# A change to a kernel

A Trainium2 kernel in Tile for eight cores. Each change is traced through the code before it is run; then its result is given, and at the end why.

## The inputs

From the reference program:

~~~python
kernel_name = 'mk_adaln_d1_jaxref_r8_2682d9'
_drawn_inputs = setup_float32
def setup_float32(seed: int=0):
    np.random.seed(seed)
    _w = jnp.asarray
    def _L0_attn_setup():
        import jax, jax.numpy as jnp
        import numpy as np
        DIM_IN, DIM_K, DIM_V, NH = (128, 128, 128, 16)
        DK, DV = (DIM_K // NH, DIM_V // NH)
        key = jax.random.key(0)
        kx, kq, kk, kv = jax.random.split(key, 4)
        x = jax.random.normal(kx, (4, 256, DIM_IN), dtype=jnp.float32)
        Wq = jax.random.normal(kq, (DIM_K, DIM_IN), dtype=jnp.float32) / np.sqrt(DIM_IN)
        Wk = jax.random.normal(kk, (DK, DIM_IN), dtype=jnp.float32) / np.sqrt(DIM_IN)
        Wv = jax.random.normal(kv, (DV, DIM_IN), dtype=jnp.float32) / np.sqrt(DIM_IN)
        return {'x': x, 'Wq': Wq, 'Wk': Wk, 'Wv': Wv}
    _L0_attn_in = _L0_attn_setup()
    def _L0_ffn_setup():
        import jax, jax.numpy as jnp
        import numpy as np
        TOP_K = 2
        key = jax.random.key(0)
        ks = jax.random.split(key, 6)
        B, T, H, E, F = (2, 256, 128, 8, 512)
        s = 0.02
        return {'hidden_states': jax.random.normal(ks[0], (B, T, H), dtype=jnp.float32), 'router_w': jax.random.normal(ks[1], (E, H), dtype=jnp.float32) * s, 'w1': jax.random.normal(ks[2], (E, F, H), dtype=jnp.float32) * s, 'b1': jax.random.normal(ks[3], (E, F), dtype=jnp.float32) * s, 'w2': jax.random.normal(ks[4], (E, H, F), dtype=jnp.float32) * s, 'b2': jax.random.normal(ks[5], (E, H), dtype=jnp.float32) * s}
    _L0_ffn_in = _L0_ffn_setup()
    _L0_c = _w((lambda *s: np.random.randn(*s).astype(np.float32) * 0.05)(8, 128))
    _L0_wmod = _w((lambda *s: np.random.randn(*s).astype(np.float32) * 0.05)(128, 6 * 128) * 128 ** (-0.5))
    _d = {'L0_attn_x': _L0_attn_in['x'], 'L0_attn_Wq': _L0_attn_in['Wq'], 'L0_attn_Wk': _L0_attn_in['Wk'], 'L0_attn_Wv': _L0_attn_in['Wv'], 'L0_ffn_router_w': _L0_ffn_in['router_w'], 'L0_ffn_w1': _L0_ffn_in['w1'], 'L0_ffn_b1': _L0_ffn_in['b1'], 'L0_ffn_w2': _L0_ffn_in['w2'], 'L0_ffn_b2': _L0_ffn_in['b2'], 'L0_c': _L0_c, 'L0_wmod': _L0_wmod}
    _x0 = _d['L0_attn_x']
    _d['L0_attn_x'] = jax.random.normal(jax.random.fold_in(jax.random.key(0), 1), (8, 512, 128), dtype=_x0.dtype)
    del _x0
    return _d
def setup_float32(seed=0):
    import zlib
    import numpy as np
    out = dict(_drawn_inputs(seed))
    spreads = {}
    factors = {'L0_ffn_router_w': 6.366,
     'L0_ffn_w1': 6.052,
     'L0_ffn_b1': 8.0,
     'L0_ffn_w2': 5.951,
     'L0_ffn_b2': 8.0}
    for name, (base, spread) in spreads.items():
        noise = np.random.default_rng([zlib.crc32(name.encode()), seed]).standard_normal(out[name].shape)
        drawn = base * np.exp(spread * noise) if base else spread * noise
        out[name] = jnp.asarray(drawn.astype(out[name].dtype))
    for name, factor in factors.items():
        out[name] = (out[name] * factor).astype(out[name].dtype)
    return out
def setup_inputs():
    return {k: jnp.asarray(v).astype(jnp.bfloat16) for k, v in setup_float32(0).items()}
~~~

## The kernel

This version passes the check below.

~~~python
import dataclasses
from contextlib import ExitStack
from concourse import mybir
import concourse.bass as bass
from concourse.masks import make_identity
from concourse.replica_groups import get_cc_xor_peer_info
AF = mybir.ActivationFunctionType
ALU = mybir.AluOpType
BF = mybir.dt.bfloat16
F32 = mybir.dt.float32
I32 = mybir.dt.int32
U32 = mybir.dt.uint32
SCALE = 8.0 ** -0.5
EPS = 1e-5
BOUND = 70.0
GU = 6
def input_shard_spec():
    cores = ("core_a", "core_b", "hbm")
    return {"L0_attn_x": (cores, None, None), "L0_c": (cores, None)}
def kernel(tc, ins, outs):
    nc = tc.nc
    out = outs[0]
    with (
        tc.tile_pool(name="const", bufs=1) as cp,
        tc.tile_pool(name="work", bufs=1) as wp,
        tc.tile_pool(name="pp", bufs=6) as pp,
        tc.tile_pool(name="dp", bufs=1, space=bass.MemoryType.DRAM) as dp,
        tc.tile_pool(name="ps_av", bufs=1, space=bass.MemoryType.PSUM) as ps_av,
        tc.tile_pool(name="ps_mm", bufs=1, space=bass.MemoryType.PSUM) as ps_mm,
    ):
        def mm_tile():
            return ps_mm.tile([128, 512], F32, name="mm")
        def av_tile():
            return ps_av.tile([128, 512], F32, name="av")
        sc_stack = ExitStack()
        ps_sc = sc_stack.enter_context(tc.tile_pool(name="ps_sc", bufs=3, space=bass.MemoryType.PSUM))
        def sc_tile():
            return ps_sc.tile([128, 1024], F32, name="sc")
        def body(stack):
            nc.scalar.preload_act_table_set("natural_log_exp_and_others")
            xt = cp.tile([128, 4, 128], BF, name="xt")
            x_d = ins["L0_attn_x"][0]
            nc.sync.dma_start(out=xt[:, 0:2, :], in_=x_d[0:256, :].rearrange("(p t) d -> p t d", t=2))
            c_col = cp.tile([128, 1], BF, name="c_col")
            nc.sync.dma_start(out=c_col[:], in_=ins["L0_c"][0:1, :].rearrange("o p -> p o"))
            wmod = cp.tile([128, 768], BF, name="wmod")
            nc.sync.dma_start(out=wmod[:], in_=ins["L0_wmod"][:, :])
            nc.sync.dma_start(out=xt[:, 2:4, :], in_=x_d[256:512, :].rearrange("(t p) d -> p t d", t=2))
            wk = cp.tile([8, 128], BF, name="wk")
            nc.sync.dma_start(out=wk[:], in_=ins["L0_attn_Wk"][:, :])
            wq = cp.tile([128, 128], BF, name="wq")
            nc.sync.dma_start(out=wq[:], in_=ins["L0_attn_Wq"][:, :])
            wv = cp.tile([8, 128], BF, name="wv")
            nc.sync.dma_start(out=wv[:], in_=ins["L0_attn_Wv"][:, :])
            rw = cp.tile([8, 128], BF, name="rw")
            nc.sync.dma_start(out=rw[:], in_=ins["L0_ffn_router_w"][:, :])
            b2n = cp.tile([8, 128], BF, name="b2n")
            nc.sync.dma_start(out=b2n[:], in_=ins["L0_ffn_b2"][:, :])
            w1t0 = cp.tile([128, 8, 512], BF, name="w1t0")
            w2t0 = cp.tile([128, 4, 8, 128], BF, name="w2t0")
            b1z = cp.tile([128, 8, 512], BF, name="b1z")
            ident = cp.tile([128, 128], BF, name="ident")
            make_identity(nc, ident[:])
            wqT = cp.tile([128, 152], BF, name="wqT")
            nc.gpsimd.memset(wqT[:, 128:152], 0.0)
            wkT = cp.tile([128, 128], BF, name="wkT")
            nc.gpsimd.memset(wkT[:], 0.0)
            vz = cp.tile([128, 4, 48], BF, name="vz")
            nc.gpsimd.memset(vz[:], 0.0)
            nc.gpsimd.memset(vz[:, :, 24:25], 1.0)
            epsc = cp.tile([128, 1], F32, name="epsc")
            nc.gpsimd.memset(epsc[:], EPS)
            identf = cp.tile([128, 128], F32, name="identf")
            nc.gpsimd.tensor_copy(identf[:], ident[:])
            mhalf = cp.tile([128, 2], F32, name="mhalf")
            nc.gpsimd.memset(mhalf[:], -0.5)
            iot = cp.tile([128, 8], F32, name="iot")
            nc.gpsimd.iota(iot[:], pattern=[[1, 8]], base=0, channel_multiplier=0, allow_small_or_imprecise_dtypes=True)
            pidx = cp.tile([128, 1], I32, name="pidx")
            nc.gpsimd.iota(pidx[:], pattern=[[1, 1]], base=0, channel_multiplier=1)
            econ = cp.tile([128, 128], F32, name="econ")
            nc.gpsimd.affine_select(econ[:], identf[:], pattern=[[0, 128]], compare_op=ALU.not_equal, fill=-1.0, base=-127, channel_multiplier=1)
            nc.gpsimd.memset(econ[:, 127:128], 0.0)
            onesf = cp.tile([128, 128], F32, name="onesf")
            nc.gpsimd.memset(onesf[:], 1.0)
            xn2f = [wp.tile([128, 2, 128], F32, name=f"xn2f{h}") for h in range(2)]
            wb = [wp.tile([128, 2, 128], BF, name=f"wb{h}") for h in range(2)]
            for h in range(2):
                nc.gpsimd.memset(xn2f[h][:, :, 127:128], 1.0)
                nc.gpsimd.memset(wb[h][:], 0.0)
            ones16 = cp.tile([128, 17], F32, name="ones16")
            nc.gpsimd.memset(ones16[:], 1.0)
            nc.gpsimd.affine_select(ones16[:, 0:16], ones16[:, 0:16], pattern=[[-8, 16]], compare_op=ALU.is_ge, fill=0.0, base=0, channel_multiplier=1)
            nc.gpsimd.affine_select(ones16[:, 0:16], ones16[:, 0:16], pattern=[[8, 16]], compare_op=ALU.is_ge, fill=0.0, base=7, channel_multiplier=-1)
            b2r = cp.tile([128, 128], BF, name="b2r")
            nc.gpsimd.memset(b2r[:], 0.0)
            nc.gpsimd.memset(b1z[:].rearrange("p e f -> p (e f)").bitcast(F32), 0.0)
            w1r = ins["L0_ffn_w1"].rearrange("e f z -> (e f) z")
            w1o = w1t0[:].rearrange("p e f -> p (e f)").unsqueeze(1)
            for i in range(2):
                nc.sync.dma_start_transpose(out=w1o[:, :, 2048 * i:2048 * i + 2048], in_=w1r[2048 * i:2048 * i + 2048, :])
            w2r = ins["L0_ffn_w2"].rearrange("e h f -> (e h) f")
            w2o = w2t0[:].rearrange("p t e h -> p t (e h)")
            for i in range(2):
                nc.sync.dma_start_transpose(out=w2o[:, :, 512 * i:512 * i + 512], in_=w2r[512 * i:512 * i + 512, :])
            nc.sync.dma_start(out=b1z[127:128, :, :], in_=ins["L0_ffn_b1"].rearrange("(o e) f -> o e f", o=1))
            wg16 = cp.tile([128, 2, 128], BF, name="wg16")
            for a in range(2):
                base = wmod[:, 256 + 16 * a:256 + 16 * a + 128]
                nc.gpsimd.tensor_copy(
                    wg16[:, a, :].rearrange("p (g h d) -> p g h d", g=4, h=2),
                    dataclasses.replace(base, ap=[base.ap[0], [32, 4], [8, 2], [1, 16]]))
            mv = wp.tile([128, 4, 2], F32, name="mv1")
            rs1 = wp.tile([128, 4], F32, name="rs1")
            lnv = wp.tile([128, 4], F32, name="lnv")
            xn = wp.tile([128, 4, 128], BF, name="xn")
            hT = wp.tile([128, 512], BF, name="hT")
            kT = wp.tile([128, 512], BF, name="kT")
            qT = [wp.tile([128, 512], BF, name=f"qT{j}") for j in range(4)]
            def stats(t):
                st = wp.tile([128, 6], F32, name=f"st1{t}")
                nc.vector.bn_stats(st[:], xt[:, t, :])
                return st
            def rstd(a):
                s = slice(2 * a, 2 * a + 2)
                nc.scalar.activation(lnv[:, s], mv[:, s, 1], AF.Ln, bias=epsc[:])
                nc.scalar.activation(rs1[:, s], lnv[:, s], AF.Exp, scale=-0.5)
            def norm(t):
                nc.vector.tensor_scalar(xn[:, t, :], xt[:, t, :], mv[:, t, 0:1], rs1[:, t:t + 1], op0=ALU.subtract, op1=ALU.mult)
            def spin(o, n):
                nc.tensor.matmul(o[:, 0:n], lhsT=warm[:, 0:128], rhs=warm[:, 0:n], start=True, stop=True)
            def proj(o, w, half):
                nc.tensor.matmul(o, lhsT=w, rhs=hT[:, 256 * half:256 * half + 256], start=True, stop=True)
            def wqv(j):
                return wqT[:, 8 * j:8 * j + 128]
            with tc.manual_schedule(engines={mybir.EngineType.DVE}):
                warm = cp.tile([128, 512], BF, name="warm")
                nc.vector.memset(warm[:], 0.0)
                pj = sc_tile()
                for i in range(14):
                    spin(pj[:], 256)
                st = [stats(t) for t in range(2)]
                nc_ = wp.tile([128, 1], F32, name="nc_")
                nc.vector.tensor_scalar(nc_[:], c_col[:], -1.0, 80.0, op0=ALU.mult, op1=ALU.min)
                for t in range(2):
                    nc.vector.bn_aggr(mv[:, t, :], st[t][:])
                ec = wp.tile([128, 1], F32, name="ec")
                nc.scalar.activation(ec[:], nc_[:], AF.Exp)
                rstd(0)
                ec1 = wp.tile([128, 1], F32, name="ec1")
                nc.vector.tensor_scalar(ec1[:], ec[:], 1.0, None, op0=ALU.add)
                rc = wp.tile([128, 1], F32, name="rc")
                nc.vector.reciprocal(rc[:], ec1[:])
                sc = wp.tile([128, 1], BF, name="sc")
                nc.vector.tensor_tensor(sc[:], rc[:], c_col[:], op=ALU.mult)
                for t in range(2):
                    norm(t)
                pm, pw = mm_tile(), av_tile()
                pwb = pw[:].bitcast(BF)
                for i in range(2):
                    nc.tensor.matmul(pm[:, i:i + 1], lhsT=wmod[:, 128 * i:128 * i + 128], rhs=sc[:], start=True, stop=True)
                sa = cp.tile([128, 1], F32, name="sa")
                ca1 = cp.tile([128, 1], F32, name="ca1")
                nc.vector.tensor_scalar(ca1[:], pm[:, 1:2], 1.0, None, op0=ALU.add)
                nc.vector.tensor_copy(sa[:], pm[:, 0:1])
                pt = [sc_tile(), sc_tile()]
                def xpose(a):
                    ptb = pt[a][:].bitcast(BF)
                    for k in range(2):
                        nc.tensor.transpose(ptb[:, 128 * k:128 * k + 128], xn[:, 2 * a + k, :], ident[:])
                def modul(a):
                    ptb = pt[a][:].bitcast(BF)
                    nc.vector.tensor_scalar(hT[:, 256 * a:256 * a + 256], ptb[:, 0:256], ca1[:], sa[:], op0=ALU.mult, op1=ALU.add)
                spin(pt[0][:], 256)
                xpose(0)
                nc.tensor.transpose(pwb[:, 128:136], wk[:], ident[0:8, 0:8])
                nc.tensor.transpose(pwb[:, 0:128], wq[:], ident[:])
                nc.scalar.copy(
                    wkT[:].rearrange("p (g d) -> p g d", g=4)[:, :, 0:8],
                    pwb[:, 128:136].unsqueeze(1).to_broadcast([128, 4, 8]),
                )
                nc.scalar.copy(wqT[:, 0:128], pwb[:, 0:128])
                st = [stats(t) for t in (2, 3)]
                modul(0)
                for t in range(2):
                    nc.vector.bn_aggr(mv[:, 2 + t, :], st[t][:])
                rstd(1)
                pk, pq = mm_tile(), av_tile()
                for i in range(2):
                    spin(pt[1][:], 256)
                proj(pk[:, 0:256], wkT[:], 0)
                proj(pq[:, 0:256], wqv(0), 0)
                for i in range(4):
                    spin(pt[1][:], 256)
                nc.vector.tensor_copy(kT[:, 0:256], pk[:, 0:256])
                nc.scalar.copy(qT[0][:, 0:256], pq[:, 0:256])
                for t in range(2):
                    norm(2 + t)
            pexp = {}
            def scores(u, into=None):
                half, j, ktp = u // 8, (u % 8) // 2, u % 2
                tl = [sc_tile(), sc_tile()]
                for k in range(2):
                    kt = 2 * ktp + k
                    for g in range(4):
                        gp, gi = divmod(g, 2)
                        nc.tensor.matmul(
                            tl[gp][:, 512 * gi + 256 * k:512 * gi + 256 * k + 256],
                            lhsT=kT[32 * g:32 * g + 32, 128 * kt:128 * kt + 128],
                            rhs=qT[j][32 * g:32 * g + 32, 256 * half:256 * half + 256],
                            start=True, stop=True,
                        )
                ps = []
                for gp in range(2):
                    p = into[gp] if into else pp.tile([128, 1024], BF, name="p")
                    nc.scalar.activation(p[:], tl[gp][:], AF.Exp, scale=SCALE)
                    ps.append(p)
                pexp[u] = ps
            def av(u, pav):
                j, ktp = (u % 8) // 2, u % 2
                a, hh = divmod(j, 2)
                ps = pexp.pop(u)
                for k in range(2):
                    kt = 2 * ktp + k
                    for g in range(4):
                        gp, gi = divmod(g, 2)
                        nc.tensor.matmul(
                            pav[32 * g:32 * g + 32, 256 * a:256 * a + 256],
                            lhsT=vz[:, kt, 16 - 16 * hh:48 - 16 * hh],
                            rhs=ps[gp][:, 512 * gi + 256 * k:512 * gi + 256 * k + 256],
                            start=(hh == 0 and kt == 0), stop=(hh == 1 and kt == 3),
                            skip_group_check=True,
                            tile_position=(0, 32 * g),
                        )
            def t_flag():
                ab = wp.tile([128, 2], F32, name="ab")
                sq = wp.tile([128, 2], F32, name="sq")
                for i, t in enumerate((qT[0], kT)):
                    nc.vector.tensor_reduce(ab[:, i:i + 1], t[:], axis=mybir.AxisListType.X, op=ALU.max, apply_absolute_value=True)
                nc.vector.tensor_tensor(sq[:], ab[:], ab[:], op=ALU.mult)
                p = mm_tile()
                spin(p, 512)
                nc.tensor.matmul(p[0:1, 0:16], lhsT=sq[:, 0:1], rhs=ones16[:, 0:16], start=True, stop=True)
                nc.tensor.matmul(p[0:1, 16:17], lhsT=sq[:, 1:2], rhs=ones16[:, 16:17], start=True, stop=True)
                qk = wp.tile([1, 2], F32, name="qk")
                nc.vector.tensor_reduce(qk[:, 0:1], p[0:1, 0:16], axis=mybir.AxisListType.X, op=ALU.max)
                nc.vector.tensor_scalar(qk[:, 1:2], p[0:1, 16:17], 0.25, qk[:, 0:1], op0=ALU.mult, op1=ALU.mult)
                unsafe = wp.tile([1, 1], I32, name="unsafe")
                nc.vector.tensor_scalar(unsafe[:], qk[:, 1:2], (BOUND / SCALE) ** 2, 0.0, op0=ALU.is_le, op1=ALU.is_equal)
                engs = [mybir.EngineType.PE, mybir.EngineType.Activation, mybir.EngineType.DVE]
                return nc.values_load(unsafe[0:1, 0:1], engines=engs, min_val=0, max_val=1)
            def true_max():
                pm5 = wp.tile([128, 1], I32, name="pm5")
                nc.vector.tensor_scalar(pm5[:], pidx[:], 31, None, op0=ALU.bitwise_and)
                low = wp.tile([128, 1], F32, name="low")
                nc.vector.tensor_scalar(low[:], pm5[:], 8, None, op0=ALU.is_lt)
                one8 = wp.tile([128, 1], F32, name="one8")
                nc.vector.tensor_scalar(one8[:], pm5[:], 8, None, op0=ALU.is_equal)
                nm = wp.tile([128, 128], BF, name="nm")
                nc.vector.memset(nm[:], 0.0)
                for j in range(4):
                    for t in range(4):
                        for gp in range(2):
                            s_ = sc_tile()
                            for gi in range(2):
                                r = slice(64 * gp + 32 * gi, 64 * gp + 32 * gi + 32)
                                nc.tensor.matmul(s_[:, 512 * gi:512 * gi + 512], lhsT=qT[j][r, 128 * t:128 * t + 128], rhs=kT[r, :], start=True, stop=True)
                            rm = wp.tile([128, 2], F32, name="rm")
                            nc.vector.tensor_reduce(rm[:], s_[:].rearrange("p (a b) -> p a b", a=2), axis=mybir.AxisListType.X, op=ALU.max)
                            for gi in range(2):
                                c_ = 64 * gp + 32 * gi + 8
                                nc.vector.tensor_scalar(nm[:, c_:c_ + 1], rm[:, gi:gi + 1], -1.0, None, op0=ALU.mult)
                        pt_ = mm_tile()
                        ptb = pt_[:].bitcast(BF)[:, 0:128]
                        nc.tensor.transpose(ptb, nm[:], ident[:])
                        q_ = qT[j][:, 128 * t:128 * t + 128]
                        nc.vector.scalar_tensor_tensor(q_, q_, low[:], ptb, op0=ALU.mult, op1=ALU.add)
                nc.vector.tensor_scalar(kT[:], kT[:], one8[:], None, op0=ALU.add)
            def guard(flag, u, pav):
                with tc.If(flag > 0):
                    true_max()
                    for i in range(u + 2):
                        if i < u:
                            scores(i)
                            av(i, pav)
                        else:
                            scores(i, pexp[i])
            gate16 = cp.tile([128, 2], F32, name="gate16")
            gbc = cp.tile([128, 1], F32, name="gbc")
            cb1 = cp.tile([128, 1], F32, name="cb1")
            sb_ = cp.tile([128, 1], F32, name="sb_")
            qb = cp.tile([128, 128], BF, name="qb")
            qf = cp.tile([128, 128], F32, name="qf")
            dgb = cp.tile([128, 128], F32, name="dgb")
            gbB = cp.tile([128, 128], F32, name="gbB")
            rwT = cp.tile([128, 8], F32, name="rwT")
            rwQ = cp.tile([128, 8], F32, name="rwQ")
            w1T = cp.tile([128, 8, 512], BF, name="w1T")
            w2T = cp.tile([128, 8, 4, 128], BF, name="w2T")
            def t_k1q1():
                p = mm_tile()
                proj(p[:, 0:256], wkT[:], 1)
                pw2 = av_tile()
                nc.tensor.transpose(pw2[:].bitcast(BF)[:, 0:8], wv[:], ident[0:8, 0:8])
                proj(pw2[:, 256:512], wqv(1), 0)
                nc.vector.tensor_copy(kT[:, 256:512], p[:, 0:256])
                nc.vector.tensor_copy(wvT[:], pw2[:].bitcast(BF)[:, 0:8])
                nc.vector.tensor_copy(qT[1][:, 0:256], pw2[:, 256:512])
            wvT = cp.tile([128, 8], BF, name="wvT")
            def t_vq2():
                p = mm_tile()
                spin(p, 256)
                spin(p, 256)
                for kt in range(4):
                    nc.tensor.matmul(p[:, 8 * kt:8 * kt + 8], lhsT=hT[:, 128 * kt:128 * kt + 128], rhs=wvT[:], start=True, stop=True)
                proj(p[:, 256:512], wqv(2), 0)
                nc.vector.tensor_copy(vz[:, :, 16:24], p[:, 0:32].rearrange("p (k d) -> p k d", k=4))
                nc.vector.tensor_copy(qT[2][:, 0:256], p[:, 256:512])
            def t_q3mod():
                p = mm_tile()
                spin(p, 512)
                spin(p, 256)
                proj(p[:, 0:256], wqv(3), 0)
                pb = p[:].bitcast(BF)
                nc.tensor.transpose(pb[:, 512:520], rw[:], ident[0:8, 0:8])
                for a in range(2):
                    nc.tensor.matmul(p[:, 384 + a:385 + a], lhsT=wg16[:, a, :], rhs=sc[:], start=True, stop=True)
                for o, i in ((2, 5), (3, 3), (4, 4)):
                    nc.tensor.matmul(p[:, 384 + o:385 + o], lhsT=wmod[:, 128 * i:128 * i + 128], rhs=sc[:], start=True, stop=True)
                nc.vector.tensor_copy(qT[3][:, 0:256], p[:, 0:256])
                nc.vector.tensor_copy(rwT[:], pb[:, 512:520])
                p = p[:, 384:389]
                md = wp.tile([128, 5], F32, name="md")
                nc.vector.tensor_copy(md[:], p[:, 0:5])
                nc.vector.tensor_scalar(cb1[:], md[:, 4:5], 1.0, None, op0=ALU.add)
                g3 = md[:, 0:3]
                sgn = wp.tile([128, 3], F32, name="sgn")
                nc.vector.tensor_scalar(sgn[:], g3, 0.0, 2.0, op0=ALU.is_ge, op1=ALU.mult)
                ngm = wp.tile([128, 3], F32, name="ngm")
                nc.vector.tensor_scalar(ngm[:], g3, -1.0, 0.25, op0=ALU.mult, op1=ALU.max)
                mag = wp.tile([128, 3], F32, name="mag")
                nc.vector.tensor_tensor(mag[:], g3, ngm[:], op=ALU.max)
                gt = wp.tile([128, 3], F32, name="gt")
                nc.vector.scalar_tensor_tensor(gt[:], sgn[:], -1.0, mag[:], op0=ALU.add, op1=ALU.mult)
                pm8 = wp.tile([128, 1], I32, name="pm8")
                nc.vector.tensor_scalar(pm8[:], pidx[:], 8, None, op0=ALU.bitwise_and)
                msk = wp.tile([128, 1], F32, name="msk")
                nc.vector.tensor_scalar(msk[:], pm8[:], 0, None, op0=ALU.is_equal)
                gm = wp.tile([128, 2], F32, name="gm")
                nc.vector.tensor_scalar(gm[:], gt[:, 0:2], 1.0, msk[:], op0=ALU.subtract, op1=ALU.mult)
                nc.vector.tensor_scalar(gate16[:], gm[:], 1.0, None, op0=ALU.add)
                nc.vector.tensor_copy(gbc[:], gt[:, 2:3])
                nc.vector.tensor_copy(sb_[:], md[:, 3:4])
                nc.vector.tensor_scalar(qf[:], econ[:], cb1[:], None, op0=ALU.mult)
                nc.vector.tensor_copy(qf[:, 127:128], sb_[:])
                nc.vector.tensor_copy(qb[:], qf[:])
                nc.vector.tensor_scalar(dgb[:], identf[:], gbc[:], None, op0=ALU.mult)
            def t_q4(j):
                p = mm_tile()
                spin(p, 512)
                proj(p[:, 0:256], wqv(j), 1)
                proj(p[:, 256:512], wqv(j + 1), 1)
                nc.vector.tensor_copy(qT[j][:, 256:512], p[:, 0:256])
                nc.vector.tensor_copy(qT[j + 1][:, 256:512], p[:, 256:512])
            def t_gbrw():
                p = mm_tile()
                spin(p, 256)
                nc.tensor.matmul(p[:, 0:128], lhsT=onesf[:], rhs=dgb[:], start=True, stop=True)
                nc.tensor.matmul(p[:, 128:136], lhsT=qf[:], rhs=rwT[:], start=True, stop=True)
                nc.vector.tensor_copy(gbB[:], p[:, 0:128])
                nc.vector.tensor_copy(rwQ[:], p[:, 128:136])
                nc.vector.tensor_tensor(b2r[0:8, :], b2n[:], gbB[0:8, :], op=ALU.mult)
            def t_w2(e):
                nc.gpsimd.tensor_tensor(
                    w2T[:, e, :, :], w2t0[:, :, e, :],
                    gbB[:].unsqueeze(1).to_broadcast([128, 4, 128]), op=ALU.mult)
            def t_w1(e, p=None, c0=0, c1=512, o=0):
                if p is None:
                    p = mm_tile()[:]
                    spin(p, 512)
                nc.tensor.matmul(p[:, o:o + c1 - c0], lhsT=qb[:], rhs=w1t0[:, e, c0:c1], start=True, stop=True)
                return lambda: nc.vector.tensor_tensor(w1T[:, e, c0:c1], p[:, o:o + c1 - c0], b1z[:, e, c0:c1], op=ALU.add)
            accS = [wp.tile([128, 2, 256], BF, name=f"accS{h}") for h in range(2)]
            x1 = [wp.tile([128, 2, 128], F32, name=f"x1{h}") for h in range(2)]
            xTb = [wp.tile([128, 256], BF, name=f"xTb{h}") for h in range(2)]
            xTf = [wp.tile([128, 256], F32, name=f"xTf{h}") for h in range(2)]
            acc = [wp.tile([128, 2, 128], F32, name=f"acc{h}") for h in range(2)]
            wts = [wp.tile([128, 2, 8], F32, name=f"wts{h}") for h in range(2)]
            def post_evac(h, pav, a):
                nc.vector.tensor_scalar(accS[h][:, a, :], pav[:, 256 * a:256 * a + 256], gate16[:, a:a + 1], None, op0=ALU.mult)
            def post1(h, pt):
                pb = pt.bitcast(BF)[:, 0:512]
                pv = pb.rearrange("p (t g a q) -> p t g a q", t=2, g=4, a=2)
                for t in range(2):
                    for a in range(2):
                        nc.tensor.transpose(pv[:, t, :, a, :], accS[h][:, a, 128 * t:128 * t + 128], ident[:])
                ph = pb.rearrange("p (s q) -> p s q", q=16)
                rec = wp.tile([128, 32], F32, name=f"rec{h}")
                nc.vector.reciprocal(rec[:].unsqueeze(2), ph[:, :, 8:9])
                at = wp.tile([128, 32, 8], F32, name=f"at{h}")
                nc.vector.tensor_tensor(at[:], ph[:, :, 0:8], rec[:].unsqueeze(2).to_broadcast([128, 32, 8]), op=ALU.mult)
                nc.vector.tensor_tensor(
                    x1[h][:].rearrange("p a b -> p (a b)"), at[:].rearrange("p a b -> p (a b)"),
                    xt[:, 2 * h:2 * h + 2, :].rearrange("p a b -> p (a b)"), op=ALU.add)
                mv2 = wp.tile([128, 2, 2], F32, name=f"mv2{h}")
                for t in range(2):
                    st = wp.tile([128, 6], F32, name=f"st2{h}{t}")
                    nc.vector.bn_stats(st[:], x1[h][:, t, :])
                    nc.vector.bn_aggr(mv2[:, t, :], st[:])
                ve = wp.tile([128, 2], F32, name=f"ve{h}")
                nc.vector.tensor_scalar(ve[:], mv2[:, :, 1], EPS, None, op0=ALU.add)
                rs = wp.tile([128, 2], F32, name=f"rs2{h}")
                nc.gpsimd.tensor_tensor(rs[:], ve[:], mhalf[:], op=ALU.pow)
                for t in range(2):
                    nc.vector.tensor_scalar(xn2f[h][:, t, 0:127], x1[h][:, t, 0:127], mv2[:, t, 0:1], rs[:, t:t + 1], op0=ALU.subtract, op1=ALU.mult)
            def post2(h, pt):
                for t in range(2):
                    nc.tensor.transpose(pt[:, 128 * t:128 * t + 128], xn2f[h][:, t, :], identf[:])
                nc.vector.tensor_copy(xTb[h][:], pt[:, 0:256])
                nc.vector.tensor_copy(xTf[h][:], pt[:, 0:256])
            def post3(h, pt, use_exp):
                for t in range(2):
                    nc.tensor.matmul(pt[:, 8 * t:8 * t + 8], lhsT=xTf[h][:, 128 * t:128 * t + 128], rhs=rwQ[:], start=True, stop=True)
                lg = pt[:, 0:16].rearrange("p (a b) -> p a b", a=2)
                mx = wp.tile([128, 2, 8], F32, name=f"mx{h}")
                ix = wp.tile([128, 2, 8], U32, name=f"ix{h}")
                for t in range(2):
                    nc.vector.max_with_indices(mx[:, t, :], ix[:, t, :], lg[:, t, :])
                df = wp.tile([128, 2], F32, name=f"df{h}")
                nc.vector.tensor_tensor(df[:].unsqueeze(2), mx[:, :, 1:2], mx[:, :, 0:1], op=ALU.subtract)
                ixf = wp.tile([128, 2, 8], F32, name=f"ixf{h}")
                nc.vector.tensor_copy(ixf[:].rearrange("p a b -> p (a b)"), ix[:].rearrange("p a b -> p (a b)"))
                w01 = wp.tile([128, 2, 2], F32, name=f"w01{h}")
                tw = wp.tile([128, 2], F32, name=f"tw{h}")
                if use_exp:
                    nc.scalar.activation(tw[:], df[:], AF.Exp)
                    e1 = wp.tile([128, 2], F32, name=f"e1{h}")
                    nc.vector.tensor_scalar(e1[:], tw[:], 1.0, None, op0=ALU.add)
                    nc.vector.reciprocal(w01[:, :, 0], e1[:])
                    nc.vector.tensor_tensor(w01[:, :, 1], w01[:, :, 0], tw[:], op=ALU.mult)
                else:
                    nc.scalar.activation(tw[:], df[:], AF.Tanh, scale=0.5)
                    nc.vector.tensor_scalar(w01[:, :, 0], tw[:], -0.5, 0.5, op0=ALU.mult, op1=ALU.add)
                    nc.vector.tensor_scalar(w01[:, :, 1], tw[:], 0.5, 0.5, op0=ALU.mult, op1=ALU.add)
                ws = []
                for k in range(2):
                    eq = wp.tile([128, 2, 8], F32, name=f"eq{h}_{k}")
                    nc.vector.tensor_tensor(
                        eq[:], iot[:].unsqueeze(1).to_broadcast([128, 2, 8]),
                        ixf[:, :, k:k + 1].to_broadcast([128, 2, 8]), op=ALU.is_equal)
                    wk = wp.tile([128, 2, 8], F32, name=f"wk{h}_{k}")
                    nc.vector.tensor_tensor(wk[:], eq[:], w01[:, :, k:k + 1].to_broadcast([128, 2, 8]), op=ALU.mult)
                    ws.append(wk)
                nc.vector.tensor_tensor(wts[h][:], ws[0][:], ws[1][:], op=ALU.add)
                nc.vector.tensor_copy(wb[h][:, :, 0:8], wts[h][:])
            wbT = [wp.tile([128, 256], BF, name=f"wbT{h}") for h in range(2)]
            def post4(h, pt):
                ptb = pt.bitcast(BF)
                for t in range(2):
                    nc.tensor.transpose(ptb[:, 128 * t:128 * t + 128], wb[h][:, t, :], ident[:])
                nc.vector.tensor_copy(wbT[h][:], ptb[:, 0:256])
            def post5(h, pt):
                for t in range(2):
                    nc.tensor.matmul(pt[:, 128 * t:128 * t + 128], lhsT=wbT[h][:, 128 * t:128 * t + 128], rhs=b2r[:], start=True, stop=True)
                if h == 0:
                    nc.vector.tensor_tensor(acc[h][:].rearrange("p a b -> p (a b)"), pt[:, 0:256], x1[h][:].rearrange("p a b -> p (a b)"), op=ALU.add)
                else:
                    nc.vector.tensor_tensor(acc[h][:, 0, :], pt[:, 0:128], acc[h][:, 0, :], op=ALU.add)
                    nc.vector.tensor_tensor(acc[h][:, 1, :], pt[:, 128:256], x1[h][:, 1, :], op=ALU.add)
            pavs = {}
            def spun(n):
                p = mm_tile()
                for i in range(n):
                    spin(p, 512)
                return p[:]
            def do_w1(e):
                t_w1(e)()
            def with_w1(n, half, f):
                p = spun(n)
                ev = t_w1(7, p, 256 * half, 256 * half + 256, 256)
                f(p)
                ev()
            misc = {
                1: [t_q3mod],
                2: [lambda: t_q4(0)],
                3: [lambda: t_q4(2)],
                4: [t_gbrw, lambda: flags.append(t_flag())],
                5: [lambda: open_cc(), lambda: do_w1(0)],
                6: [lambda: do_w1(1)],
                7: [lambda: do_w1(2)],
                8: [lambda: post_evac(0, pavs[0], 0), lambda: post_evac(0, pavs[0], 1), lambda: do_w1(3)],
                9: [lambda: post1(0, spun(2))],
                10: [lambda: do_w1(4)],
                11: [lambda: do_w1(5)],
                12: [lambda: post2(0, spun(1))],
                13: [lambda: with_w1(1, 0, lambda p: post3(0, p, True))],
                14: [lambda: do_w1(6)],
                15: [lambda: with_w1(1, 1, lambda p: post4(0, p))],
            }
            for e in range(8):
                misc[5 + e].append(lambda e=e: t_w2(e))
            parts = [(0, 2), (2, 3), (3, 4)]
            ev = [cp.tile([128, 8, 256], BF, name="ev0")]
            ev += [dp.tile([8, 128, 128], BF, name=f"ev{k}") for k in (1, 2)]
            nc.gpsimd.memset(ev[0][:].rearrange("p a b -> p (a b)").bitcast(F32), 0.0)
            for k in (1, 2):
                nc.sync.dma_start(out=ev[k][:].flatten().rearrange("(p x) -> p x", p=128), in_=ev[0][:].rearrange("p a b -> p (a b)")[:, 0:1024])
            ccs = []
            def open_cc():
                ccs.append(stack.enter_context(tc.collective(replica_groups=[list(range(8))], shared_outs=[e_[:] for e_ in ev], sems=3)))
            def deliver(i):
                cc = ccs[0]
                lo, hi = parts[i]
                for arm in tc.SwitchCoreId([mybir.EngineType.Pool], n=128):
                    r = arm.logical % 8
                    base = arm.logical - r
                    if r == 0:
                        if i == 0:
                            cc.wait_entry_barrier(synchronizes=[e_[:] for e_ in ev])
                        tot = 0
                        for s in range(1, 8):
                            tot += bin(get_cc_xor_peer_info(base + s, s).peer_dma_mask).count("1")
                        cc.wait_inc(cc.sems[i], tot, acquire=[ev[i][:]])
                    else:
                        peer = get_cc_xor_peer_info(arm.logical, r)
                        cc.remote_dma(
                            ev[0][:, r, :] if i == 0 else ev[i][r, :, :], outb[:, lo:hi, :].rearrange("p a b -> p (a b)"),
                            remote_sem=cc.sems[i], pid=peer.peer_pid, routing_id=peer.peer_routing_id, dma_engine_mask=peer.peer_dma_mask)
                if i == 0:
                    o = out[:, 0:256, :].rearrange("r (p t) d -> p r (t d)", t=2)
                    nc.sync.dma_start(out=o[:, 0, :], in_=outb[:, 0:2, :].rearrange("p t d -> p (t d)"))
                    nc.sync.dma_start(out=o[:, 1:8, :], in_=ev[0][:, 1:8, :])
                else:
                    rows = slice(128 + 128 * i, 256 + 128 * i)
                    nc.sync.dma_start(out=out[0, rows, :], in_=outb[:, lo, :])
                    nc.sync.dma_start(out=out[1:8, rows, :], in_=ev[i][1:8, :, :])
            flags = []
            scores(0)
            xpose(1)
            modul(1)
            t_k1q1()
            for u in range(16):
                if u + 1 < 16:
                    scores(u + 1)
                if u == 0:
                    t_vq2()
                if u >= 1:
                    h = (u - 1) // 8
                    if h not in pavs:
                        pavs[h] = av_tile()[:]
                    av(u - 1, pavs[h])
                for f in misc.get(u, []):
                    f()
                if u == GU:
                    guard(flags[0], u, pavs[0])
            nc.scalar.preload_act_table_set("gelu_and_others")
            sc_stack.close()
            ps_h = stack.enter_context(tc.tile_pool(name="ps_h", bufs=6, space=bass.MemoryType.PSUM, reuse_waits="tile"))
            def h_tile():
                return ps_h.tile([128, 512], F32, name="h")
            outb = cp.tile([128, 4, 128], BF, name="outb")
            aseq = [(0, 0, 2, e, 2 * k, 2) for e in range(8) for k in range(2)]
            aseq += [(1, t, t + 1, e, 0, 4) for t in range(2) for e in range(8)]
            bseq = [(0, 0, 2, e) for e in range(8)] + [(1, t, t + 1, e) for t in range(2) for e in range(8)]
            ges = {}
            nb = [0]
            def moe_a(h, lo, hi, e, f0, nf):
                n = 128 * (hi - lo)
                ph = h_tile()
                for k in range(nf):
                    ft = f0 + k
                    nc.tensor.matmul(ph[:, n * k:n * k + n], lhsT=w1T[:, e, 128 * ft:128 * ft + 128], rhs=xTb[h][:, 128 * lo:128 * hi], start=True, stop=True)
                g_ = pp.tile([128, 512], BF, name="g", bufs=8)
                nc.scalar.activation(g_[:], ph[:], AF.Gelu)
                for k in range(nf):
                    for t in range(lo, hi):
                        ges[(h, t, e, f0 + k)] = g_[:, n * k + 128 * (t - lo):n * k + 128 * (t - lo) + 128]
            def moe_b(h, lo, hi, e):
                po = ((mm_tile, av_tile, h_tile)[nb[0] % (2 if h == 0 else 3)]())[:]
                nb[0] += 1
                for t in range(lo, hi):
                    for ft in range(4):
                        nc.tensor.matmul(po[:, 128 * t:128 * t + 128], lhsT=ges.pop((h, t, e, ft)), rhs=w2T[:, e, ft, :], start=(ft == 0), stop=(ft == 3))
                for t in range(lo, hi):
                    dst = outb[:, 2 * h + t, :] if e == 7 else acc[h][:, t, :]
                    src = x1 if (h, t, e) == (1, 0, 0) else acc
                    nc.vector.scalar_tensor_tensor(dst, po[:, 128 * t:128 * t + 128], wts[h][:, t, e:e + 1], src[h][:, t, :], op0=ALU.mult, op1=ALU.add)
            ai = [0]
            def upto(n):
                while ai[0] <= n and ai[0] < len(aseq):
                    moe_a(*aseq[ai[0]])
                    ai[0] += 1
            av(15, pavs[1])
            post_evac(1, pavs[1], 0)
            post_evac(1, pavs[1], 1)
            upto(2)
            post5(0, h_tile()[:])
            upto(3)
            post1(1, h_tile()[:])
            upto(4)
            before = {
                4: [lambda: post2(1, h_tile()[:])],
                5: [lambda: post3(1, h_tile()[:], False)],
                9: [lambda: post4(1, h_tile()[:])],
                11: [lambda: post5(1, h_tile()[:])],
            }
            for i, bs in enumerate(bseq):
                upto(2 * i + 4 if i < 8 else i + 10)
                for f in before.get(i, []):
                    f()
                moe_b(*bs)
                if i in (7, 15, 23):
                    deliver((i - 7) // 8)
        with ExitStack() as stack, tc.manual_schedule(engines={mybir.EngineType.PE, mybir.EngineType.Activation, mybir.EngineType.Pool}):
            body(stack)
~~~

## The check

Each version is built for the chip and then run in the instruction-level simulator with its race detector on. The run must end, and the outputs must be finite and agree with the reference within bounds. A version can fail by a data race, a semaphore race, a deadlock, NaN or inf, wrong values, a read of memory that it has not written, or a refusal by the build. The simulator fills memory that was never written with NaN and refuses most reads of bytes that still belong to an earlier tile. Tile gives a tile its slot at its first write; tiles of one tag take their slots in the order in which the code first writes them, while other ready work may be reordered; a deadlock over slots is found when the kernel is built.

## Change 1, to the kernel above

~~~diff
--- before.py
+++ after.py
@@ -13,7 +13,7 @@
 SCALE = 8.0 ** -0.5
 EPS = 1e-5
 BOUND = 70.0
-GU = 6
+GU = 7
 def input_shard_spec():
     cores = ("core_a", "core_b", "hbm")
     return {"L0_attn_x": (cores, None, None), "L0_c": (cores, None)}
@@ -88,7 +88,7 @@
             for h in range(2):
                 nc.gpsimd.memset(xn2f[h][:, :, 127:128], 1.0)
                 nc.gpsimd.memset(wb[h][:], 0.0)
-            ones16 = cp.tile([128, 17], F32, name="ones16")
+            ones16 = cp.tile([128, 32], BF, name="ones16")
             nc.gpsimd.memset(ones16[:], 1.0)
             nc.gpsimd.affine_select(ones16[:, 0:16], ones16[:, 0:16], pattern=[[-8, 16]], compare_op=ALU.is_ge, fill=0.0, base=0, channel_multiplier=1)
             nc.gpsimd.affine_select(ones16[:, 0:16], ones16[:, 0:16], pattern=[[8, 16]], compare_op=ALU.is_ge, fill=0.0, base=7, channel_multiplier=-1)
@@ -232,21 +232,25 @@
                             skip_group_check=True,
                             tile_position=(0, 32 * g),
                         )
+            sqs = [wp.tile([128, 512], BF, name=f"sq{i}") for i in range(2)]
+            nmx = wp.tile([16, 2], F32, name="nmx")
+            def t_square():
+                for i, t in enumerate((qT[0], kT)):
+                    nc.gpsimd.tensor_tensor(sqs[i][:], t[:], t[:], op=ALU.mult)
+            def t_norms(i):
+                p = mm_tile()
+                nc.tensor.matmul(p[0:16, :], lhsT=ones16[:, 16 * i:16 * i + 16], rhs=sqs[i][:], start=True, stop=True)
+                nc.vector.tensor_reduce(nmx[:, i:i + 1], p[0:16, :], axis=mybir.AxisListType.X, op=ALU.max)
             def t_flag():
-                ab = wp.tile([128, 2], F32, name="ab")
-                sq = wp.tile([128, 2], F32, name="sq")
-                for i, t in enumerate((qT[0], kT)):
-                    nc.vector.tensor_reduce(ab[:, i:i + 1], t[:], axis=mybir.AxisListType.X, op=ALU.max, apply_absolute_value=True)
-                nc.vector.tensor_tensor(sq[:], ab[:], ab[:], op=ALU.mult)
+                qk = wp.tile([16, 1], F32, name="qk")
+                nc.vector.tensor_tensor(qk[:], nmx[:, 0:1], nmx[:, 1:2], op=ALU.mult)
                 p = mm_tile()
                 spin(p, 512)
-                nc.tensor.matmul(p[0:1, 0:16], lhsT=sq[:, 0:1], rhs=ones16[:, 0:16], start=True, stop=True)
-                nc.tensor.matmul(p[0:1, 16:17], lhsT=sq[:, 1:2], rhs=ones16[:, 16:17], start=True, stop=True)
-                qk = wp.tile([1, 2], F32, name="qk")
-                nc.vector.tensor_reduce(qk[:, 0:1], p[0:1, 0:16], axis=mybir.AxisListType.X, op=ALU.max)
-                nc.vector.tensor_scalar(qk[:, 1:2], p[0:1, 16:17], 0.25, qk[:, 0:1], op0=ALU.mult, op1=ALU.mult)
+                nc.tensor.matmul(p[0:1, 0:16], lhsT=qk[:], rhs=identf[0:16, 0:16], start=True, stop=True)
+                top = wp.tile([1, 1], F32, name="top")
+                nc.vector.tensor_reduce(top[:], p[0:1, 0:16], axis=mybir.AxisListType.X, op=ALU.max)
                 unsafe = wp.tile([1, 1], I32, name="unsafe")
-                nc.vector.tensor_scalar(unsafe[:], qk[:, 1:2], (BOUND / SCALE) ** 2, 0.0, op0=ALU.is_le, op1=ALU.is_equal)
+                nc.vector.tensor_scalar(unsafe[:], top[:], 4.0 * (BOUND / SCALE) ** 2, 0.0, op0=ALU.is_le, op1=ALU.is_equal)
                 engs = [mybir.EngineType.PE, mybir.EngineType.Activation, mybir.EngineType.DVE]
                 return nc.values_load(unsafe[0:1, 0:1], engines=engs, min_val=0, max_val=1)
             def true_max():
@@ -482,11 +486,11 @@
                 ev()
             misc = {
                 1: [t_q3mod],
-                2: [lambda: t_q4(0)],
-                3: [lambda: t_q4(2)],
-                4: [t_gbrw, lambda: flags.append(t_flag())],
+                2: [lambda: t_q4(0), lambda: t_square()],
+                3: [lambda: t_q4(2), lambda: t_norms(0)],
+                4: [t_gbrw, lambda: t_norms(1)],
                 5: [lambda: open_cc(), lambda: do_w1(0)],
-                6: [lambda: do_w1(1)],
+                6: [lambda: flags.append(t_flag()), lambda: do_w1(1)],
                 7: [lambda: do_w1(2)],
                 8: [lambda: post_evac(0, pavs[0], 0), lambda: post_evac(0, pavs[0], 1), lambda: do_w1(3)],
                 9: [lambda: post1(0, spun(2))],
~~~

### Trace

1. The hunks in order.
- `GU` goes from 6 to 7, so `guard` is traced at u == 7.
- `ones16` becomes bf16 [128, 32] instead of fp32 [128, 17]; the memset and the two `affine_select` lines on columns 0:16 stay.
- `sqs` (two bf16 [128, 512]) and `nmx` (fp32 [16, 2]) are added. `t_square` runs on Pool. `t_norms(i)` takes one "mm" PSUM tile, one matmul and one reduction. `t_flag` loses `ab`, `sq` and two matmuls, gains `qk` [16, 1], a matmul against `identf[0:16, 0:16]`, `top`, and a new threshold.
- `misc`: `t_square` at u=2, `t_norms(0)` at 3, `t_norms(1)` at 4, `t_flag` at 6 before `do_w1(1)`.

2. `ones16` contents. The first select keeps p - 8m >= 0 and the second keeps 7 - p + 8m >= 0, so column m is 1 for p in 8m..8m+7. Columns 16:32 keep the 1.0 of the full memset. Every read column is written: `16 * i:16 * i + 16` gives 0:16 and 16:32. No other line of the kernel names `ones16`. 0 and 1 are exact in bf16. Does any matmul now mix dtypes? `t_norms` pairs bf16 `ones16` with bf16 `sqs`; `t_flag` pairs fp32 `qk` with fp32 `identf`. Neither mixes.

3. Are the inputs of `t_square` complete at u=2? `qT[0][:, 0:256]` is written in the opening section and `[:, 256:512]` by `t_q4(0)`, which stands just before `t_square` in `misc[2]`. `kT[:, 0:256]` is written in the opening section, and 256:512 by `t_k1q1` before the loop. So all 512 columns exist on all 128 partitions. The padding rows of `kT` are real zeros: `wkT` is memset to 0.0 and only 8 columns of each 32 are filled.

4. Legality on Pool: `nc.gpsimd.tensor_tensor(sqs[i][:], t[:], t[:], op=ALU.mult)` has SBUF operands only, so the rule that GpSimd cannot touch PSUM is met. The Trainium skill warns that consecutive Pool instructions are no barrier between Q7 cores. Here both squares read DVE or ScalarE output, elementwise, and the consumer is PE, so no Pool instruction reads another's output here. `ones16`'s memset and selects are also partition-local.

5. `t_norms(0)`: `lhsT=ones16[:, 0:16]` is [128, 16], `rhs=sqs[0]` is [128, 512], and the output `p[0:16, :]` is 16 partitions by 512 fp32, exactly one 2 KiB bank. K is 128 on both sides. start=True overwrites. The reduction reads the same 16x512, so nothing unwritten is read. `nmx[:, 0:1]` becomes, per head m, the maximum of |q|^2 over tokens. `t_norms(1)` sums all 128 rows of the squared `kT`; since the 8 key rows stand in four groups, each of the 16 rows holds 4 max|k|^2. Both columns of `nmx` are thus written before `qk`.

6. `t_flag`: `qk = nmx[:, 0:1] * nmx[:, 1:2]` is 4|q|^2|k|^2 per head, with both inputs starting at partition 0, so they share a quadrant. The matmul has K=16, M=1, N=16: out[0, n] = qk[n]. `spin(p, 512)` writes p first; the second start=True overwrites columns 0:16, and only those are reduced. The threshold `4.0 * (BOUND / SCALE) ** 2` carries the same 4, so the test is |q||k| SCALE <= 70. Is the missing 0.25 an error? No: the factor moved to the constant and came from four key copies in step 5. The polarity, `is_le` and then equality with 0.0, is unchanged. With (70 * 2.83)^2 about 39200 and products of squared norms of roughly 10^3 for this data, the flag is 0. Rounding of squares to bf16 changes it by under a percent.

7. PSUM slots. "mm" has one buffer. At u=3: `t_q4(2)` takes it, two DVE copies free it, `t_norms(0)` takes it, one reduction frees it. At u=4: `t_gbrw`, `t_norms(1)`. At u=5 `do_w1(0)`; at u=6 `t_flag`, then `do_w1(1)`. Could PE stop in a cycle? PE at `t_norms(0)` waits for Pool's square; Pool waits for DVE copies of `t_q4(0)`, whose matmuls are earlier on PE. Pool's manual order places `t_square` after setup operations and before `open_cc` and `t_w2(0)`. Setup waits only on DMA and Pool data. The chain has no backward edge. DVE's reduction and `unsafe` depend only on earlier work.

8. The flag's life. `flags` is filled at u=6; `if u == GU: guard(flags[0], u, pavs[0])` reads it at u=7. `values_load` names PE, Activation and DVE, which are the engines inside the guard. `unsafe` is written by DVE before it. The load now follows `open_cc`, but the guarded branch already stood after that call, at u=6 against u=5. No line makes the collective depend on the flag.

9. `guard` with u=7. Before it, `scores(8)` was issued and `av(6)` done. The loop runs i = 0..8: i = 0..6 replay `scores` and `av`; i = 7 and 8 rewrite `pexp[7]` and `pexp[8]`. Both keys exist, as `av` has popped only 0..6. Index 8 is half 1, j 0: it reads `qT[0][:, 256:512]`, which `true_max` has also rewritten. `pavs[0]` is right for every replayed `av`, since `av(7)` first happens at u=8.

10. Accumulation in the replay: i=0 has start (hh 0, kt 0) and overwrites columns 0:256; i=4 starts columns 256:512; i=5 and 6 add; then `av(7)` at u=8 finishes kt 2 and 3. The bits cleared at i=4 include a=0's columns, but those ended at i=3. `post_evac(0, ...)` is at u=8 after `av(7)`. A premature evacuation is therefore excluded.

11. Slots inside the If: "p" has 6 buffers; `pexp[7]` and `pexp[8]` hold 4, leaving 2 for each replayed `scores(i)`, freed by `av(i)`. The earlier position held 6 and 7, also 4. "sc" has 3 buffers and each replay asks for 2. `true_max` uses "mm" after `do_w1(2)` has evacuated. No slot count grew.

12. Later changes of `qT[0]` and `kT` by `true_max` follow the reads of `t_square`; Tile tracks that order, and the flag itself depends on those squares. SBUF grows by about 2 KiB from a sum near 100 KiB, far from the limit. Tags `sq0`, `sq1`, `nmx`, `top` are new, and the former `sq` and `ab` are gone.

13. No fault is met. The riskiest new access is PE's read of Pool-written `sqs` in the one-slot "mm" chain; the tracked write in `t_square` and the acyclic order of step 7 close it. The moved guard is closed by the index run of step 9. The forecast is a pass, with a little doubt about builder checks not printed.

Verdict before the run: it passes the check (chance of passing: 92 in 100).

### Result

The version passed the check.

## Why change 1 passed

A near version deadlocked:

~~~text
concourse.bass_interp.DeadlockException: Deadlock detected!
Tile av_664 (needed by I-665, InstMatmult from kernel.py::227) is waiting for a slot of tag 'av' (without tag= or offset=, a tile's tag is its name) of pool 'ps_av' (bufs=1); all of that tag's slots are held by av_378.
If the tiles on a line above must be live at the same time, raise bufs= for their tag or give some of them another tag.
Core 0, ins I-666, InstMatmult from kernel.py::227 deadlocked waiting for instruction I-665, InstMatmult from kernel.py::227 to start in instruction I-666
[cut]
~~~

From that version to this one:

~~~diff
--- before.py
+++ after.py
@@ -14,5 +14,5 @@
 EPS = 1e-5
 BOUND = 70.0
-GU = 9
+GU = 7
 def input_shard_spec():
     cores = ("core_a", "core_b", "hbm")
@@ -487,10 +487,10 @@
             misc = {
                 1: [t_q3mod],
-                2: [lambda: t_q4(0)],
-                3: [lambda: t_q4(2), lambda: t_square()],
-                4: [t_gbrw],
-                5: [lambda: open_cc(), lambda: do_w1(0), lambda: t_norms(0)],
-                6: [lambda: do_w1(1), lambda: t_norms(1)],
-                7: [lambda: do_w1(2), lambda: flags.append(t_flag())],
+                2: [lambda: t_q4(0), lambda: t_square()],
+                3: [lambda: t_q4(2), lambda: t_norms(0)],
+                4: [t_gbrw, lambda: t_norms(1)],
+                5: [lambda: open_cc(), lambda: do_w1(0)],
+                6: [lambda: flags.append(t_flag()), lambda: do_w1(1)],
+                7: [lambda: do_w1(2)],
                 8: [lambda: post_evac(0, pavs[0], 0), lambda: post_evac(0, pavs[0], 1), lambda: do_w1(3)],
                 9: [lambda: post1(0, spun(2))],
~~~

The easiest break was the position of `guard`, which replays `av(i, pav)` into `pavs[0]`. `ps_av` has `bufs=1`, so `pavs[0]` must have its last access before the first write of `pavs[1]`. At u == 9, `h = (u - 1) // 8` becomes 1, `pavs[h] = av_tile()[:]` names a new tile, and `av(8, pavs[1])` writes it.

`GU = 7` keeps this right. The guard replays i = 0..6 at u == 7, `av(7)` completes the sum at u == 8, and `post_evac(0, ...)` then reads it. All of this precedes u == 9.

With `GU = 9`, the guard came after `av(8, pavs[1])` in the same trip, yet still wrote `pavs[0]`. The message says `av_664` waits for the only slot, held by `av_378`, and that line 227 needs it. By the hunk that begins at line 232 with `skip_group_check=True`, line 227 is the matmul in `av`. The first write of `pavs[0]` at u == 1 precedes every moved line, so the two tiles are `pavs[1]` and `pavs[0]`. The other lines of the diff move `t_square`, `t_norms` and `t_flag`, none of which takes an "av" tile. The matmul could not start until the guard released the old tile, and the guard stood behind that matmul on PE under the manual schedule. The slot rule comes from the code's `bufs=1` and the message.

Two further consequences of `GU = 9`, not run: the replay would come after `post_evac` had read `pavs[0]`, and it would send `av(8)`, which belongs to half 1, into `pavs[0]`.

On a chip. No chip run of this version is shown, and a pass in the simulator leaves that open.

The trace in hindsight. The forecast was right. Steps 9 and 10 decided it: the replay is i = 0..8, `av` covers 0..6, and `post_evac` follows `av(7)` at u == 8.

The gap is that no step counted the "av" slot. Step 11's "No slot count grew" covers "p", "sc" and "mm", and step 13 ranks the "mm" chain as riskiest, while the near version's run shows the one-slot "av" lifetime as a limit on moving the guard. Step 6's "roughly 10^3" is an estimate, not a sum.

The pass settles step 13's doubt about builder checks. It does not show the taken branch of the guard giving right values: by step 6's estimate the flag is 0 and that branch was not run.

To carry over. When a guarded replay moves later in an unrolled loop, check that its last write to a tile in a one-buffer pool still precedes the first write of that tag's next tile, and precedes the tile's evacuation.
